# A change to a kernel

A Trainium2 kernel in Tile. Each change is traced through the code before it is run; then its result is given, and at the end why.

## The inputs

From the reference program:

~~~python
kernel_name = 'mk_conv_seq_d2_conv_nhwc96_6575f0'
~~~

The reference program's inputs, by name, type and shape:

~~~text
x: float32 [4, 128, 96, 96]
L0_conv_g_w: float32 [64, 128]
L0_conv_g_b: float32 [64]
L0_conv_theta_w: float32 [64, 128]
L0_conv_theta_b: float32 [64]
L0_conv_phi_w: float32 [64, 128]
L0_conv_phi_b: float32 [64]
L0_conv_W_w: float32 [128, 64]
L0_conv_W_b: float32 [128]
L0_conv_bn_gamma: float32 [128]
L0_conv_bn_beta: float32 [128]
L0_conv_bn_mean: float32 [128]
L0_conv_bn_var: float32 [128]
L1_conv_g_w: float32 [64, 128]
L1_conv_g_b: float32 [64]
L1_conv_theta_w: float32 [64, 128]
L1_conv_theta_b: float32 [64]
L1_conv_phi_w: float32 [64, 128]
L1_conv_phi_b: float32 [64]
L1_conv_W_w: float32 [128, 64]
L1_conv_W_b: float32 [128]
L1_conv_bn_gamma: float32 [128]
L1_conv_bn_beta: float32 [128]
L1_conv_bn_mean: float32 [128]
L1_conv_bn_var: float32 [128]
~~~

## The kernel

This version passes the check below. Parts that the changes do not touch are left out, as marked.

~~~python
from contextlib import ExitStack
import concourse.bass as bass
import concourse.tile as tile
from concourse import mybir
from concourse.bass import ts
from concourse.masks import make_identity
from concourse._compat import with_exitstack
F32 = mybir.dt.float32
I32 = mybir.dt.int32
AF = mybir.ActivationFunctionType
ALU = mybir.AluOpType
AX = mybir.AxisListType
PSUM = bass.MemoryType.PSUM
P = 128
B, C, CI, H, W = 4, 128, 64, 96, 96
HW = H * W
NK = (H // 2) * (W // 2)
QT = 512
NQ = HW // QT
KT = 128
NKT = NK // KT
GT = 6
CC = 4 * W
# ... lines 24 to 28 left out
PT = 2 * QT
NP = HW // PT
KB = 2
NB = NKT // KB
FIRST = 7
NU = 4
UB = 3
UN = 4 * W
UK = UN // 4
TB = NKT // 2
STEPS = (8, 9, 11, 12, 14, 17, 20, 23)
THETAS = 6
ALONE = (1, 10)
LOADS = (4, 12)
# ... lines 43 to 49 stand in the diff
NORM, PROJECT = (1, 11), (3, 13)
PREPARE = (1, 4, 10)
SQ = 32
EXPS = 5
WARM = (5, 3)
CYCLE = 2 * NB
ORDER = ((0, 0), (1, 0), (0, 1), (2, 0), (1, 1), (3, 0), (2, 1), (3, 1))
# ... lines 57 to 62 stand in the diff
    nc = tc.nc
    const = ctx.enter_context(tc.tile_pool(name="const", bufs=1))
    prep = ctx.enter_context(tc.tile_pool(name="prep", bufs=1))
    xp = ctx.enter_context(tc.tile_pool(name="xp", bufs=3))
    kvp = ctx.enter_context(tc.tile_pool(name="kvp", bufs=2))
    work = ctx.enter_context(tc.tile_pool(name="work", bufs=2))
    rowp = ctx.enter_context(
        tc.tile_pool(name="rowp", bufs=2, space=bass.MemoryType.DRAM)
    )
    ps_sc = ctx.enter_context(tc.tile_pool(name="ps_sc", bufs=2, space=PSUM))
    ps_av = ctx.enter_context(tc.tile_pool(name="ps_av", bufs=1, space=PSUM))
    ps_misc = ctx.enter_context(tc.tile_pool(name="ps_misc", bufs=2, space=PSUM))
# ... lines 75 to 77 left out
    ident = const.tile([P, P], F32, name="ident")
    make_identity(nc, ident)
    eps = const.tile([P, 1], F32, name="eps")
    nc.vector.memset(eps, BN_EPS)
    nshift = const.tile([P, 1], F32, name="nshift")
    nc.vector.memset(nshift, -SHIFT)
    ones = const.tile([P, CI], F32, name="ones")
    nc.vector.memset(ones, 1.0)
    extra = len(ORDER) * NP + 1
    notes = const.tile([P, extra + 2, 2], F32, name="notes")
    nc.vector.memset(notes, 0.0)
    square_rows = const.tile([SQ, P], F32, name="square_rows")
    stage = const.tile([P, NK], F32, name="stage")
    pooled = const.tile([P, UB * UK], F32, name="pooled")
    pooled_g = const.tile([P, 2, UB * UK], F32, name="pooled_g")
    sums = [const.tile([P, 2, UN], F32, name=f"sums_{i}") for i in range(2)]
    parts = const.tile([P, SQ], F32, name="parts")
    nc.vector.memset(parts, 1.0)
    limits = const.tile([P, 2], F32, name="limits")
    for i, limit in enumerate((SUM_MAX, 1.0 / SUM_MIN)):
# ... lines 98 to 101 left out
    def slice_of(n):
        used[0] += n
        return spare[:, used[0] - n : used[0]]
    def load_part(b, xt, i, n):
        src = x[b].rearrange("c h w -> c (h w)")
        nc.sync.dma_start(out=xt[:, ts(i, HW // n)], in_=src[:, ts(i, HW // n)])
    def load_x(b, n=6):
        xt = new_x(b)
        for i in range(n):
            load_part(b, xt, i, n)
        return xt
    def as_row(src):
        return src.rearrange("(o c) -> o c", o=1)
    def transposed(src, rows, cols, name, ps=None):
        if ps is None:
            ps = ps_misc.tile([P, QT], F32, tag="misc", name=f"{name}_ps")
        nc.tensor.transpose(ps[:cols, :rows], src, ident[:rows, :rows])
        t = const.tile([cols, rows], F32, name=name)
        nc.vector.tensor_copy(t, ps[:cols, :rows])
        return t
    def turned(dst, src):
        squares = [(i, j) for i in range(src.shape[0] // SQ) for j in range(src.shape[1] // SQ)]
        def step(some):
            for i, j in some:
                nc.vector.transpose(dst[ts(j, SQ), ts(i, SQ)], src[ts(i, SQ), ts(j, SQ)])
        return [lambda n=n: step(squares[n : n + 4]) for n in range(0, len(squares), 4)]
    class Layer:
        def __init__(self, l, p):
            self.l, self.p, self.col = l, p, {}
        def load_gphi(self, engines):
            self.gphi_nat = prep.tile([2 * CI, C], F32, tag="gphi_nat", name=f"gphi_nat_{self.l}")
            for i, key in enumerate(("g", "phi")):
                engines[i].dma_start(out=self.gphi_nat[ts(i, CI), :], in_=self.p[f"{key}_w"])
        def load_theta(self, engine):
            self.theta_nat = prep.tile([CI, C], F32, tag="theta_nat", name=f"theta_nat_{self.l}")
            engine.dma_start(out=self.theta_nat, in_=self.p["theta_w"])
        def load_W(self, engine):
            self.W_nat = slice_of(CI)
            engine.dma_start(out=self.W_nat, in_=self.p["W_w"])
            self.g_b = slice_of(CI)
            engine.dma_start(out=self.g_b, in_=self.p["g_b"].partition_broadcast(C))
        def make_std(self):
            self.std = prep.tile([C, 1], F32, name=f"std_{self.l}")
            nc.scalar.activation(self.std, self.col["bn_var"], AF.Sqrt, bias=eps)
        def make_gphi(self):
# ... lines 147 to 154 stand in the diff
        def steps_gphi(self):
            self.gphi = const.tile([C, 2 * CI], F32, name=f"gphiT_{self.l}")
            return turned(self.gphi, self.gphi_nat)
        def steps_mixed(self):
            low, high = slice(0, CI), slice(CI, P)
            g, phi = slice(0, CI), slice(CI, 2 * CI)
            m = self.mixed = const.tile([P, 7, CI], F32, name=f"mixed_{self.l}")
            w, theta = self.gphi, self.theta
            sub, add = nc.vector.tensor_sub, nc.vector.tensor_add
            def crossed():
                nc.scalar.copy(m[low, 3, :], theta[high])
                nc.scalar.copy(m[high, 1:3, :], w[low].rearrange("p (i c) -> p i c", i=2))
                nc.scalar.copy(m[high, 5, :], theta[low])
            def lower():
# ... lines 169 to 174 left out
            def upper():
                for i in (1, 2):
                    sub(m[high, i, :], m[high, i, :], w[high, phi])
                sub(m[high, 3, :], w[high, g], w[high, phi])
                sub(m[high, 4, :], w[high, g], theta[high])
                sub(m[high, 5, :], m[high, 5, :], theta[high])
            def crossed_again():
                nc.scalar.copy(m[high, 6, :], m[low, 6, :])
                nc.scalar.copy(m[low, 0, :], m[high, 0, :])
            def last():
                add(m[high, 6, :], m[high, 6, :], w[high, phi])
            return [crossed, lower, upper, crossed_again, last]
        def steps_theta(self):
# ... lines 188 to 242 stand in the diff
            self.begin("scale")
            ps = self.pss[0][:, :2]
            for h in range(2):
                nc.tensor.matmul(
                    ps[ts(h, CI), :], lhsT=ones[:CI, :], rhs=self.total[:CI, :],
                    start=True, stop=True,
                )
            nc.vector.reciprocal(self.alpha, ps)
# ... lines 251 to 259 stand in the diff
            def step():
                self.begin(f"half_{k}")
# ... lines 262 to 268 stand in the diff
                    own, other = self.own(l)
                    nc.vector.scalar_tensor_tensor(
                        self.V[other, :], self.pss[l][other, :CI], -0.5, ident[other, other],
                        op0=ALU.mult, op1=ALU.add,
                    )
            return step
        def whole(self, k, c):
            def step():
                cols = ts(1, CI)
                for first in range(2):
                    for l in range(2):
                        own, other = self.own(l)
                        Xt, V = self.X[l][other, :], self.V[other, :]
                        rows, lhsT, rhs = ((own, Xt, V), (other, V, Xt))[first]
                        nc.tensor.matmul(
                            self.pss[1 - l][rows, cols], lhsT=lhsT, rhs=rhs, start=True, stop=True
                        )
                for l in range(2):
                    nc.scalar.activation(
                        self.X[l], self.pss[1 - l][:, cols], AF.Identity, scale=2.0 * c
                    )
            return step
        def product(self, name, rhs, take):
            def step():
                self.begin(name)
# ... lines 294 to 300 stand in the diff
                    take(l, self.pss[l][:CI, :CI])
            return step
        def residual(self):
# ... lines 304 to 321 stand in the diff
                self.square, rest, big, rest, op0=ALU.mult, op1=ALU.mult
            )
            nc.vector.tensor_reduce(self.total[:, :1], self.square, AX.X, ALU.add)
            nc.vector.tensor_scalar(
                notes[:, extra, :1], self.total[:, :1], self.own_alpha,
                SUM_MAX / RESIDUAL / big, ALU.mult, ALU.mult,
# ... lines 328 to 335 stand in the diff
                )
        def steps(self):
            low, todo = NEWTON_LOW, []
            for k in range(NEWTON):
# ... lines 340 to 363 stand in the diff
        nc.vector.memset(rows, 0.0)
        for i, (w, key) in enumerate(wanted):
            n = w.p[key].shape[0]
            engine.dma_start(
                out=rows[i : i + 1, :].rearrange("o (h n) -> o h n", n=n),
                in_=as_row(w.p[key]).unsqueeze(1).to_broadcast([1, C // n, n]),
            )
        def make():
            cols = const.tile([C, SQ], F32, name=f"cols_{name}")
            for step in turned(cols, rows):
                step()
            for i, (w, key) in enumerate(wanted):
                w.col[key] = cols[:, i : i + 1]
        return make
    def two_banks(name):
        return [ps_misc.tile([P, QT], F32, tag="misc", name=f"{name}_{i}") for i in range(2)]
    def crosswise(part, take):
        def half(step):
            for c in range(2):
                for i in range(2):
                    out, lhsT, rhs = part(i, ts(i ^ step, CI), c)
                    nc.tensor.matmul(out, lhsT=lhsT, rhs=rhs, start=step == 0, stop=step == 1)
        return (lambda: half(0)), (lambda: half(1)), take
    class Block:
        def __init__(self, xt, w, store, name):
            self.xt, self.w, self.store, self.name = xt, w, store, name
            self.whole, self.gphi = False, stage
        def begin_keys(self):
# ... lines 392 to 395 left out
            if not self.whole:
                self.thetas = rowp.tile([P, HW // 2], F32, tag="thetas", name=f"thetas_{name}")
        def keys_of(self, k, c, h):
            if self.whole:
# ... lines 400 to 404 left out
        def chunk(self, k, rows):
            first, height, left, width = ((0, 8, 0, 64), (8, 8, 0, 64), (0, 16, 64, 32))[k % 3]
# ... lines 407 to 417 left out
        def products(self, k, ps, upper=True, lower=True):
# ... lines 419 to 421 left out
            cols = slice(0 if upper else QT // 2, QT if lower else QT // 2)
# ... lines 423 to 477 left out
        def square(self, i, k):
# ... lines 479 to 484 left out
    class Unit:
# ... lines 486 to 497 left out
        def pixels(self, j, rows):
            halves = self.blk.xt[rows, :].rearrange("p (c n) -> p c n", c=2)
# ... lines 500 to 528 left out
        def both(self, *some):
            self.pss = two_banks(f"unit_ps_{self.name}")
            self.A, self.B = (ps[:, :UN] for ps in self.pss)
            for c in range(2):
                for bank, (lhsT, rhs) in zip(self.pss, some):
                    nc.tensor.matmul(
                        bank[ts(c, CI), :UN], lhsT=lhsT, rhs=rhs[:, c, :], start=True, stop=True
                    )
# ... lines 537 to 550 left out
        def split_sum(self):
            for i in range(2):
                cols = ts(i, UN // 2)
                nc.scalar.copy(self.s[:, 5, cols], self.pss[i][:, cols])
        def second(self):
# ... lines 556 to 597 left out
        def sixth_sum(self):
            bias = self.blk.w.col["theta_b"]
# ... lines 600 to 612 left out
        def seventh_sum(self):
            bias = self.blk.w.col["theta_b"]
# ... lines 615 to 629 left out
        def pool(self, side, j, i):
            to = pooled if side else pooled_g[:, self.u % 2, :]
            nc.vector.tensor_reduce(
                to[:, ts(j, UK)].rearrange("p (h w) -> p h w", w=W // 2),
                self.s[:, i, :].rearrange("p (h a w b) -> p h w a b", a=2, b=2, w=W // 2),
                AX.XY,
                ALU.max,
            )
        def pools(self):
# ... lines 639 to 642 left out
            ] + (
                [(23, lambda: self.square(0)), (24, lambda: self.square(1))] if self.u % 2 else []
            ) + ([(23, self.centring), (26, self.spread)] if self.u == 0 else [(24, self.spread)])
        def centring(self):
            centre = self.blk.centre
            nc.vector.tensor_reduce(centre[:CI, :], pooled[:CI, :], AX.X, ALU.add)
            nc.vector.tensor_scalar(
                centre[:CI, :], centre[:CI, :], -1.0 / (UB * UK), None, ALU.mult
            )
        def spread(self):
            src = pooled.rearrange("p (b k) -> p b k", k=32)
            planes = self.blk.planes().rearrange("p i (t k) -> p i t k", k=KT)
            if self.u == 0:
                nc.scalar.copy(self.blk.centre[CI:, :], self.blk.centre[:CI, :])
            dst = planes[:, :, :, ts(self.u, 32)]
            nc.scalar.activation(dst[:, 0], src, AF.Identity, bias=self.blk.centre)
            for h in range(2):
                nc.scalar.copy(dst[ts(1 - h, CI), 1], dst[ts(h, CI), 0])
        def mix(self):
            self.pss = two_banks(f"mix_ps_{self.name}")
            for c in range(2):
# ... lines 664 to 670 stand in the diff
            self.mixed_g = stage[:, 2 * UN : 2 * UN + 2 * UB * UK]
            for side in range(2):
                nc.scalar.copy(
                    self.mixed_g[:, ts(side, UB * UK)], self.pss[side][:, : UB * UK]
                )
        def square(self, c):
            src = self.mixed_g[ts(c, CI), :].rearrange("p (b k) -> p b k", k=32)
            for i in range(CI // 32):
                nc.vector.transpose(
                    self.blk.gT[ts(self.u - 1 + c, 32), :, ts(i, 32)], src[ts(i, 32)]
                )
    class Pair:
        def __init__(self, blk, p, number):
            self.blk, self.p, self.number = blk, p, number
            self.name = f"{blk.name}_{p}"
# ... lines 686 to 691 stand in the diff
            return full.rearrange("p (r n) -> p r n", r=2)[:, :, ts(self.p, QT)]
        def theta(self, ps):
            for h in range(2):
                nc.tensor.matmul(
                    ps[ts(h, CI), :], lhsT=self.blk.w.theta,
                    rhs=self.runs(self.blk.xt)[:, h, :], start=True, stop=True,
                )
        def load_theta(self):
            self.th = work.tile([P, QT], F32, tag="theta", name=f"theta_{self.name}", bufs=2)
            nc.sync.dma_start(out=self.th, in_=self.blk.thetas[:, ts(self.p, QT)])
        def theta_alone(self):
            pss = two_banks(f"theta_ps_{self.name}")
            def make():
                for c in range(2):
                    for r in range(2):
                        nc.tensor.matmul(
                            pss[r][ts(c, CI), :], lhsT=self.blk.w.theta[ts(r, CI), :],
                            rhs=self.runs(self.blk.xt)[ts(r, CI), c, :],
# ... lines 710 to 715 left out
        def take_theta(self, ps):
            if self.number == 2:
                self.th = slice_of(QT)
            else:
                self.th = work.tile([P, QT], F32, tag="theta", name=f"theta_{self.name}", bufs=2)
            nc.scalar.activation(self.th, ps, AF.Identity, bias=self.blk.w.col["theta_b"])
        def scores(self, k, rowwise=False):
            ps = ps_sc.tile([P, PT], F32, tag="sc", name=f"sc_{self.name}_{k}")
# ... lines 724 to 739 left out
        def values(self, k):
# ... lines 741 to 750 left out
            if k == NKT - 1 and not self.last:
                self.halves = work.tile([P, PT], F32, tag="halves", name=f"halves_{self.name}")
                nc.scalar.copy(self.halves, self.av)
        def last_denominators(self):
            n = QT // 2
            self.rc = self.sum[:, :QT]
            own, other = self.rc[:, :n], self.rc[:, n:]
# ... lines 758 to 769 left out
            for k in range(n // P):
                cols = ts(k, P)
# ... lines 772 to 779 left out
        def folds(self):
            low, high, n = slice(0, CI), slice(CI, P), QT // 2
            quads = [(i, i ^ 1, i % 2) for i in range(P // SQ)]
            folded = lambda: self.sum[:, :n]
            def cross():
                self.turned = work.tile(
# ... lines 786 to 789 left out
            def add():
                for h in range(2):
                    nc.gpsimd.dma_start(
                        out=self.turned[ts(h, CI)], in_=self.sum[ts(h, CI), ts(h, QT)],
                        accum_op=ALU.add,
# ... lines 795 to 800 left out
            def add_again():
                for i, j, k in quads:
                    nc.gpsimd.dma_start(
                        out=folded()[ts(i, SQ)], in_=self.turned[ts(i, SQ), ts(k, n)],
                        accum_op=ALU.add,
                    )
            def turn():
                turned, m = self.turned[:, :n], n // SQ
# ... lines 809 to 812 left out
                both = work.tile([P, 2, SQ], F32, tag="both", name=f"both_{self.name}", bufs=1)
# ... lines 814 to 831 left out
        def turn(self, h):
            if h == 0:
                self.turned = work.tile(
# ... lines 835 to 837 left out
            nc.vector.tensor_reduce(
                parts[:, ts(h, QT // SQ)],
                self.turned.rearrange("p (b k) -> p b k", k=SQ), AX.X, ALU.add,
            )
        def invert(self):
            four = square_rows.rearrange("p (k q) -> p k q", q=SQ)
            both = work.tile([P, 2, SQ], F32, tag="both", name=f"both_{self.name}", bufs=1)[:SQ]
            for k in range(P // SQ):
                nc.vector.transpose(four[:, k, :], parts[ts(k, SQ), :])
            nc.vector.tensor_reduce(
                both[:, 0, :], four.rearrange("p k q -> p q k"), AX.X, ALU.add
            )
            nc.vector.reciprocal(both[:, 1, :], both[:, 0, :])
            nc.vector.tensor_reduce(notes[:SQ, self.number, :], both, AX.X, ALU.add)
            self.rc = self.halves[:, QT:]
            rows = stage[CI : CI + 4, : QT // 2]
            nc.sync.dma_start(
                out=rows.rearrange("r (b k) -> r b k", k=SQ), in_=both[:, 1, :]
            )
            for i in range(4):
                nc.sync.dma_start(
                    out=self.rc[ts(i // 2, CI), ts(i % 2, QT // 2)],
                    in_=rows[i : i + 1, :].unsqueeze(1).to_broadcast([1, CI, QT // 2]),
                )
        def add_halves(self):
            self.y = self.halves[:, :QT]
            if self.number < late:
                nc.gpsimd.dma_start(out=self.y, in_=self.halves[:, QT:], accum_op=ALU.add)
            else:
                nc.vector.tensor_add(self.y, self.y, self.halves[:, QT:])
        def normalise(self):
            nc.vector.tensor_mul(self.y, self.y, self.rc)
        def multiply(self):
            self.pss = two_banks(f"W_ps_{self.name}")
            n = QT // 2
            if self.folded:
# ... lines 874 to 905 stand in the diff
                        out=here[CI:, :, ts(c, n)],
                        in_=self.y[ts(c, CI), :].rearrange("p (h n) -> p h n", h=2),
                        accum_op=ALU.add,
                    )
            elif self.number < late:
                for h in range(2):
                    nc.scalar.activation(
                        self.halves[:, ts(h, QT)], self.pss[h], AF.Identity,
                        bias=self.blk.w.shift,
                    )
                nc.gpsimd.dma_start(
                    out=here, in_=self.halves.rearrange("p (r n) -> p r n", r=2),
                    accum_op=ALU.add,
                )
            else:
                for h in range(2):
                    dst = here[:, h, :]
                    nc.vector.scalar_tensor_tensor(
                        dst, self.pss[h], self.blk.w.shift, dst, op0=ALU.add, op1=ALU.add
                    )
                self.put()
        def put(self):
            if self.blk.store is not None:
                nc.sync.dma_start(out=self.runs(self.blk.store), in_=self.runs(self.blk.xt))
        def finish(self, check, result):
            n = QT // 2
            good = check()
            y = work.tile([P, PT], F32, tag="halves", name=f"halves_{self.name}")
            for i in range(2):
                rows = [slice(r, r + 1) for r in range(2)] if i == 0 else [slice(0, 2)]
                for r in rows:
                    here = [t.rearrange("p (r n) -> p r n", r=2)[:, r, ts(i, n)] for t in (y, self.av)]
                    rc = self.rc[:, ts(i, n)].unsqueeze(1).to_broadcast([P, r.stop - r.start, n])
                    nc.vector.tensor_mul(*here, rc)
            last = ps_sc.tile([P, PT], F32, tag="sc", name=f"W_ps_{self.name}")
            pss = [[last[:, ts(h, QT)] for h in range(2)], two_banks(f"W_ps_{self.name}")]
            def part(full, i):
                return self.runs(full)[:, :, ts(i, n)]
            nc.tensor.matmul(
                pss[1][1][:, :n], lhsT=ident, rhs=part(self.blk.xt, 1)[:, 1, :],
                start=True, stop=False,
            )
            for i in range(2):
                for r in range(2):
                    for c in range(2):
# ... lines 951 to 957 stand in the diff
            result(good)
            for i in range(2):
                here = part(self.blk.xt, i)
                for h in range(2):
                    dst, ps = here[:, h, :], pss[i][h][:, :n]
                    if i and h:
                        nc.scalar.activation(dst, ps, AF.Identity, bias=self.blk.w.shift)
                    else:
                        nc.vector.scalar_tensor_tensor(
                            dst, ps, self.blk.w.shift, dst, op0=ALU.add, op1=ALU.add
                        )
                nc.sync.dma_start(out=part(self.blk.store, i), in_=here)
    def thetas(both):
        pss = two_banks(f"theta_ps_{both[0].name}")
        def part(i, rows, c):
            pair = both[i]
            return (
                pss[i][ts(c, CI), :], pair.blk.w.theta[rows, :],
                pair.runs(pair.blk.xt[rows, :])[:, c, :],
            )
        def take():
            for i in range(2):
                both[i].take_theta(pss[i])
        return crosswise(part, take)
    ws = [Layer(l, p) for l, p in enumerate(layers)]
    ws[0].load_gphi((nc.scalar, nc.sync))
    xs = {0: load_x(0, 12)}
    ws[0].load_theta(nc.scalar)
    first_cols = columns(
        [(ws[0], "theta_b"), (ws[0], "bn_var"), (ws[1], "bn_var")], "first", nc.scalar,
# ... lines 988 to 990 left out
    rest = ("bn_gamma", "bn_beta", "bn_mean", "W_b")
    other_cols = columns(
        [(w, key) for w in ws for key in rest] + [(ws[1], "theta_b")], "other", nc.sync
# ... lines 994 to 1002 left out
    def begin(n):
        blocks[n].begin_keys()
# ... lines 1005 to 1007 left out
    total = len(pairs) * NB
# ... lines 1009 to 1017 left out
    for step in ws[0].steps_theta():
# ... lines 1019 to 1023 left out
    for j in range(1, FIRST):
# ... lines 1025 to 1037 left out
        for i, k in {2: [(0, 0)], 3: [(0, 1)], 4: [(0, 2)], 5: [(0, 3)], 6: [(1, 0), (1, 1)]}.get(j, []):
            b0.square(i, k)
        if j == 1:
            for w in ws:
# ... lines 1042 to 1044 left out
    after = {8: [other_cols]}
    def then(t, step):
        after[t] = after.get(t, []) + [step]
    fold = Fold()
    made = {}
    def part(w, what, i):
        if i == 0:
            made[w.l, what] = getattr(w, f"steps_{what}")()
        made[w.l, what][i]()
    def parts_of(w, what, times):
        for i, t in enumerate(times):
# ... lines 1056 to 1076 stand in the diff
    def later(t, step):
        tails.setdefault(t, []).append(step)
    for n in range(1, len(blocks)):
        first = (n - 1) * NP * NB // CYCLE * CYCLE
        later(first, lambda n=n: set_x(n))
        later(first + STEPS[3], lambda n=n: begin(n))
        for u in range(NU):
            unit, cycle = Unit(blocks[n], u), first + u * CYCLE
            units[n, u] = unit
            for i, t in enumerate(STEPS):
                assert cycle + t not in stages
                stages[cycle + t] = (unit, i)
            for i, step in unit.build() + unit.pools():
                later(cycle + i, step)
    for n in range(1, len(blocks)):
        for u in (1, 3):
            mixes[(n - 1) * NP * NB // CYCLE * CYCLE + u * CYCLE + MIX] = (n, u)
    loads = {
        6 * CYCLE + 7 + i // 2 * CYCLE + i % 2 * 7: (2, i) for i in range(6)
    } | {
        14 * CYCLE + 14 + (i + 1) // 2 * CYCLE - i % 2 * 7: (3, i) for i in range(6)
    }
    ends = {
        1: (1,), total - 3: (NKT - 8,), total - 2: (NKT - 7,), total - 1: (NKT - 6, NKT - 5),
        total: range(NKT - 4, NKT),
    }
    def is_free(t):
        q, s = 2 * (t // CYCLE), t % CYCLE
        return not (
# ... lines 1106 to 1131 stand in the diff
        even, odd = pairs[q : q + 2] if t < total else (None, None)
        first, second, take = None, *pending
        pending = (None, None)
        if t == 1:
            first = lambda: pairs[0].values(0)
        unit, stage_of = stages.get(t, (None, None))
        assert unit is None or (t not in keys and second is None)
        if t in keys:
            n, i = keys[t]
            first, *pending = blocks[n].chunks(i)
        elif unit:
            first, take = unit.steps[stage_of]
            second = unit.split_rest if stage_of == 0 else None
        elif t in mixes:
            second, take = units[mixes[t]].mix, units[mixes[t]].take_mix
        elif t == THETAS:
            first, *pending = thetas(pairs[1:3])
        elif 0 < q < NP - 1 and s in ALONE:
            second, take = pairs[q + 1 + ALONE.index(s)].theta_alone()
        elif t == total - 1:
            second, take = even.multiply, even.add
        elif gone and s in PROJECT:
# ... lines 1154 to 1162 stand in the diff
                gone = pairs[q - 2 : q]
            if s == 0 and q < late:
                for pair, at in zip((even, odd), FOLDS):
                    for i, step in zip(at, pair.folds()):
                        later(t + i, step)
            for i, at in enumerate(LOADS):
                if s == at and NP - 1 <= q < len(pairs) - 1 - i:
                    pairs[q + 1 + i].load_theta()
            if q == late and s == DRAIN:
                nc.gpsimd.drain()
            if t in loads:
                b, i = loads[t]
# ... lines 1175 to 1177 left out
        for i in range(KB):
            if t < total:
                pairs[now].scores(j * KB + i, rowwise=stage_of == 0 and i == 1)
            if i == 0 and first:
                first()
        if second:
            second()
        for i in range(KB):
            if t < total:
                pairs[now].add_up(j * KB + i)
            if i == (stage_of == 0) and take:
                take()
        if t < 2:
            b0.batch(FIRST - 2 + t)
        if t - 2 in keys and t < NB:
            b0.batch(keys[t - 2][1])
        if t:
            before, j = divmod(t - 1, NB)
            for k in ends.get(t, range(j * KB, (j + 1) * KB)):
                pairs[before].values(k)
        if t < total:
# ... lines 1199 to 1204 stand in the diff
                sooner = q == late and i == 0
                if sooner and s in (SOON, SOON + 1):
                    pair.turn(s - SOON)
                if s == (SOON + 2 if sooner else HALVES[i]):
                    pair.add_halves()
                if sooner and s == SOON + 2:
# ... lines 1211 to 1217 stand in the diff
        for i, k in squares.get(t, []):
            b0.square(i, k)
        for step in tails.pop(t, []):
            step()
        for step in after.pop(t, []):
            step()
    assert not after and not tails
    good = const.tile([P, 2], F32, name="good")
    def check():
        ps = ps_sc.tile([P, PT], F32, tag="sc", name="good_ps")[:1, :1]
        nc.vector.tensor_reduce(good, notes.rearrange("p n w -> p w n"), AX.X, ALU.add)
# ... lines 1229 to 1238 left out
def general_blocks(ctx: ExitStack, tc: tile.TileContext, x: bass.AP, layers, out: bass.AP):
    nc = tc.nc
    const = ctx.enter_context(tc.tile_pool(name="const", bufs=1))
    prep = ctx.enter_context(tc.tile_pool(name="prep", bufs=2))
    xp = ctx.enter_context(tc.tile_pool(name="xp", bufs=2))
    yp = ctx.enter_context(tc.tile_pool(name="yp", bufs=1))
    kvp = ctx.enter_context(tc.tile_pool(name="kvp", bufs=2))
    work = ctx.enter_context(tc.tile_pool(name="work", bufs=3))
# ... lines 1247 to 1249 left out
    ps_misc = ctx.enter_context(tc.tile_pool(name="ps_misc", bufs=1, space=PSUM))
    ident = const.tile([P, P], F32, name="ident")
    make_identity(nc, ident)
    eps = const.tile([P, 1], F32, name="eps")
    nc.vector.memset(eps, BN_EPS)
    def load_x(b):
        xt = xp.tile([C, HW], F32, tag="x", name=f"x_{b}")
        src = x[b].rearrange("c h w -> c (h w)")
# ... lines 1258 to 1268 left out
        ps = ps_misc.tile([P, QT], F32, tag="misc", name=f"{name}_ps")
# ... lines 1270 to 1273 left out
    def load_layer(l, p):
        w = {}
        for name, pair in (("theta", ("theta", "theta")), ("gphi", ("g", "phi"))):
            nat = prep.tile([2 * CI, C], F32, tag="wnat", name=f"{name}_nat_{l}")
            bias = const.tile([2 * CI, 1], F32, name=f"{name}_b_{l}")
# ... lines 1279 to 1289 left out
        nc.scalar.activation(std, var, AF.Sqrt, bias=eps)
        inv = const.tile([C, 1], F32, name=f"inv_{l}")
        nc.vector.reciprocal(inv, std)
        nc.vector.tensor_mul(inv, inv, gamma)
        shift = const.tile([C, 1], F32, name=f"shift_{l}")
        nc.vector.tensor_sub(shift, W_b, mean)
        nc.vector.scalar_tensor_tensor(shift, shift, inv, beta, op0=ALU.mult, op1=ALU.add)
        w["shift"] = shift
        W_nat = prep.tile([C, CI], F32, tag="Wnat", name=f"W_nat_{l}")
        nc.gpsimd.dma_start(out=W_nat, in_=p["W_w"])
        W_bn = prep.tile([C, CI], F32, tag="Wbn", name=f"W_bn_{l}")
# ... lines 1301 to 1344 left out
    def stage1(xt, w, phis, name):
# ... lines 1346 to 1349 left out
            ps = ps_misc.tile([P, QT], F32, tag="misc", name=f"theta_ps_{name}")
            nc.tensor.matmul(ps, lhsT=w["theta"], rhs=xt, start=True, stop=True)
            nc.scalar.activation(th, ps, AF.Identity, bias=w["theta_b"])
        def pair(a, c):
# ... lines 1354 to 1371 left out
            ps = ps_misc.tile([P, QT], F32, tag="misc", name=f"m_ps_{name}")
# ... lines 1373 to 1375 left out
        steps = {0: theta}
# ... lines 1377 to 1381 left out
        steps[n] = negmax
        steps[n + 2] = row
        return th, steps
    def finish(av, xt, w, dst, store, name):
# ... lines 1386 to 1392 left out
            ps = ps_misc.tile([P, QT], F32, tag="misc", name=f"W_ps_{name}")
            nc.tensor.matmul(ps, lhsT=w["W"], rhs=y, start=True, stop=True)
# ... lines 1395 to 1399 left out
        steps = {i: (lambda i=i: recip(i)) for i in range(QT // P)}
# ... lines 1401 to 1428 left out
    def block(xt, w, yt, store, name):
        gphi, phi1, gT = keys_and_values(xt, w, name)
        phis = (phi1, gphi)
        th, first = stage1(xt[:, ts(0, QT)], w, phis, f"{name}_0")
        run(first)
        ending = {}
        for i in range(NQ):
# ... lines 1436 to 1438 left out
            if i + 1 < NQ:
                nxt, steps = stage1(xt[:, ts(i + 1, QT)], w, phis, f"{name}_{i + 1}")
                hooks.append(steps)
            av = stage2(th, phi1, gT, hooks, tag)
            if yt is not None:
                dst, to = yt[:, ts(i, QT)], None
            else:
                dst = work.tile([C, QT], F32, tag="out", name=f"out_{tag}")
# ... lines 1447 to 1450 left out
    xt = load_x(0)
    ws = [load_layer(l, p) for l, p in enumerate(layers)]
    for b in range(B):
# ... lines 1454 to 1457 left out
        xt = nxt
def nonlocal_blocks(tc: tile.TileContext, x: bass.AP, layers, out: bass.AP):
    with tc.tile_pool(name="flag", bufs=1) as pool:
# ... lines 1461 to 1489 left out
~~~

## The check

Each version is built for the chip and then run in the instruction-level simulator with its race detector on. The run must end, and the outputs must be finite and agree with the reference within bounds. A version can fail by a data race, a semaphore race, a deadlock, NaN or inf, wrong values, a read of memory that it has not written, or a refusal by the build. The simulator fills memory that was never written with NaN and refuses most reads of bytes that still belong to an earlier tile. Tile gives a tile its slot at its first write; tiles of one tag take their slots in the order in which the code first writes them, while other ready work may be reordered; a deadlock over slots is found when the kernel is built.

## Change 1, to the kernel above

~~~diff
--- before.py
+++ after.py
@@ -43,7 +43,6 @@
 STORE = 3
 DRAIN = 15
 MIX = 22
-APART = (6, 15)
 FOLDS = (8, 9, 11, 12, 15), (17, 18, 20, 21, 24)
 HALVES = (11, 1)
 SOON = 8
@@ -57,6 +56,7 @@
 SHIFT = 35.0
 SUM_MIN, SUM_MAX = 1e-20, 1e30
 NEWTON, NEWTON_LOW = 14, 2.0**-20
+NEWTONS = (16, 18, 22, 25, 34, 36, 43, 52, 54, 58, 61, 70, 72, 79, 82, 88, 90)
 RESIDUAL, GROWTH = 4e-12, 16384.0
 @with_exitstack
 def shifted_blocks(ctx: ExitStack, tc: tile.TileContext, x: bass.AP, layers, out: bass.AP, flag):
@@ -147,8 +147,7 @@
             self.gphi = transposed(self.gphi_nat, 2 * CI, C, f"gphiT_{self.l}")
         def make_scale(self):
             self.W_bn = slice_of(CI)
-            self.ends = const.tile([C, 2], F32, name=f"ends_{self.l}")
-            self.inv = self.ends[:, 0:1]
+            self.inv = prep.tile([C, 1], F32, name=f"inv_{self.l}")
             nc.vector.reciprocal(self.inv, self.std)
             nc.vector.tensor_mul(self.inv, self.inv, self.col["bn_gamma"])
             nc.vector.tensor_scalar(self.W_bn, self.W_nat, self.inv, None, ALU.mult)
@@ -188,55 +187,53 @@
             self.theta = const.tile([C, CI], F32, name=f"thetaT_{self.l}")
             return turned(self.theta, self.theta_nat)
         def steps_W(self):
-            self.make_scale()
-            return turned_twice(self, self.W_bn) + [self.make_shift]
+            W = self.W = const.tile([2 * CI, C], F32, name=f"WT_{self.l}")
+            both = lambda: nc.scalar.copy(W[CI:, :], W[:CI, :])
+            return [self.make_scale] + turned_later(W[:CI, :], self) + [both, self.make_shift]
         def make_shift(self):
             nc.vector.tensor_mul(self.g_b, self.g_b, self.W_bn)
             through = prep.tile([C, 1], F32, name=f"through_{self.l}")
             nc.vector.tensor_reduce(through, self.g_b, AX.X, ALU.add)
-            shift = self.ends[:, 1:2]
+            shift = const.tile([C, 1], F32, name=f"shift_{self.l}")
             nc.vector.tensor_sub(shift, self.col["W_b"], self.col["bn_mean"])
             nc.vector.scalar_tensor_tensor(
                 shift, shift, self.inv, self.col["bn_beta"], op0=ALU.mult, op1=ALU.add
             )
             nc.vector.tensor_add(shift, shift, through)
             self.shift = shift
-        def split_ends(self):
+        def split_shift(self):
             self.upper, self.lower = (
-                const.tile([C, 2], F32, name=f"ends_{self.l}_{i}") for i in range(2)
+                const.tile([C, 1], F32, name=f"shift_{self.l}_{i}") for i in range(2)
             )
             for i, both in enumerate((self.upper, self.lower)):
                 for h in range(2):
-                    nc.scalar.copy(both[ts(h, CI), :], self.ends[ts(i, CI), :])
-    def turned_twice(layer, src):
-        W = layer.W = const.tile([2 * CI, C], F32, name=f"WT_{layer.l}")
-        return turned(W[:CI, :], src) + [lambda: nc.scalar.copy(W[CI:, :], W[:CI, :])]
+                    nc.scalar.copy(both[ts(h, CI), :], self.shift[ts(i, CI), :])
+    def turned_later(dst, layer):
+        made = []
+        def step(n):
+            if not made:
+                made.extend(turned(dst, layer.W_bn))
+            made[n]()
+        return [lambda n=n: step(n) for n in range(2)]
     class Fold:
         def __init__(self):
-            self.raw = slice_of(P)
             self.X = [slice_of(CI) for _ in range(2)]
             self.V, self.rest, self.square = (slice_of(CI) for _ in range(3))
             self.B = [slice_of(CI) for _ in range(2)]
-            self.M, self.M_bn = slice_of(CI), slice_of(CI)
             self.alpha, self.own_alpha, self.total = slice_of(2), slice_of(1), slice_of(2)
             for l, w in enumerate(ws):
-                w.fold = const.tile([P, 2, CI], F32, name=f"fold_{l}")
+                w.B = const.tile([P, CI], F32, name=f"BT_{l}")
         def own(self, l):
             return ts(l, CI), ts(1 - l, CI)
-        def steps_raw(self):
-            return [step for l, w in enumerate(ws) for step in turned(self.raw[ts(l, CI)], w.W_nat)]
-        def keys_side(self):
-            for l, w in enumerate(ws):
-                for h in range(2):
-                    nc.scalar.copy(w.fold[ts(h, CI), 0, :], self.raw[ts(l, CI), :CI])
-        def squares(self):
-            for l, w in enumerate(ws):
-                A = w.W_nat[:CI, :]
-                nc.vector.tensor_tensor(self.square[:CI, :], A, A, op=ALU.mult)
-                nc.vector.tensor_reduce(
-                    self.total[:CI, l : l + 1], self.square[:CI, :], AX.X, ALU.add
-                )
-                nc.scalar.copy(self.X[l][ts(1 - l, CI), :], A)
+        def left(self, l):
+            return ws[l].W[ts(l, CI), :CI]
+        def right(self, l):
+            return ws[l].W[ts(l, CI), CI:]
+        def squares(self, l):
+            A = ws[l].W_bn[:CI, :]
+            nc.vector.tensor_tensor(self.square[:CI, :], A, A, op=ALU.mult)
+            nc.vector.tensor_reduce(self.total[:CI, l : l + 1], self.square[:CI, :], AX.X, ALU.add)
+            nc.scalar.copy(self.X[l][ts(1 - l, CI), :], A)
         def begin(self, name):
             self.pss = two_banks(f"fold_ps_{name}")
         def scale(self):
@@ -251,9 +248,9 @@
         def init(self):
             for l in range(2):
                 own, other = self.own(l)
-                for rows, src in ((own, self.raw[own, :CI]), (other, self.X[l][other, :])):
-                    nc.vector.tensor_scalar(
-                        self.X[l][rows, :], src, self.alpha[rows, l : l + 1], None, ALU.mult
+                for rows, src in ((own, self.left(l)), (other, self.X[l][other, :])):
+                    nc.scalar.activation(
+                        self.X[l][rows, :], src, AF.Identity, scale=self.alpha[rows, l : l + 1]
                     )
                 nc.scalar.copy(self.own_alpha[own, :], self.alpha[own, l : l + 1])
         def half(self, k):
@@ -262,7 +259,7 @@
                 for l in range(2):
                     own, other = self.own(l)
                     nc.tensor.matmul(
-                        self.pss[l][other, :CI], lhsT=self.raw[own, :CI], rhs=self.X[l][own, :],
+                        self.pss[l][other, :CI], lhsT=self.left(l), rhs=self.X[l][own, :],
                         start=True, stop=True,
                     )
                 for l in range(2):
@@ -294,7 +291,7 @@
                 for l in range(2):
                     own = ts(l, CI)
                     nc.tensor.matmul(
-                        self.pss[l][:CI, :CI], lhsT=self.X[l][own, :], rhs=rhs()[own, :],
+                        self.pss[l][:CI, :CI], lhsT=self.X[l][own, :], rhs=rhs(l),
                         start=True, stop=True,
                     )
                 for l in range(2):
@@ -304,18 +301,18 @@
             cols = ts(1, CI)
             for l, w in enumerate(ws):
                 nc.tensor.matmul(
-                    self.pss[l][ts(l, CI), cols], lhsT=w.W_nat[:CI, :], rhs=self.B[l][:CI, :],
+                    self.pss[l][ts(l, CI), cols], lhsT=w.W_bn[:CI, :], rhs=self.B[l][:CI, :],
                     start=True, stop=True,
                 )
             for l in range(2):
                 own = ts(l, CI)
-                nc.vector.tensor_sub(self.rest[own, :], self.raw[own, CI:], self.pss[l][own, cols])
+                nc.vector.tensor_sub(self.rest[own, :], self.right(l), self.pss[l][own, cols])
         def first(self, l, ps):
-            nc.vector.tensor_copy(self.B[l][:CI, :], ps)
+            nc.scalar.copy(self.B[l][:CI, :], ps)
         def mended(self, l, ps):
             nc.vector.tensor_add(self.B[l][:CI, :], self.B[l][:CI, :], ps)
             for h in range(2):
-                nc.scalar.copy(ws[l].fold[ts(h, CI), 1, :], self.B[l][:CI, :])
+                nc.scalar.copy(ws[l].B[ts(h, CI), :], self.B[l][:CI, :])
         def note(self):
             rest, big = self.rest, 2.0**40
             nc.vector.scalar_tensor_tensor(
@@ -328,8 +325,7 @@
             )
         def note_growth(self):
             for l, w in enumerate(ws):
-                B = w.fold[:, 1, :]
-                nc.vector.tensor_tensor(self.square, B, B, op=ALU.mult)
+                nc.vector.tensor_tensor(self.square, w.B, w.B, op=ALU.mult)
                 nc.vector.tensor_reduce(self.total[:, :1], self.square, AX.X, ALU.add)
                 nc.vector.tensor_scalar(
                     notes[:, extra + l, 1:], self.total[:, :1], 1.0 / SUM_MIN / GROWTH, None, ALU.mult
@@ -340,24 +336,15 @@
                 c = 2.0 / (1.0 + low * (2.0 - low))
                 low *= c * (2.0 - low)
                 todo += [self.half(k), self.whole(k, c)]
-            right = lambda: self.raw[:, CI:]
-            todo += [self.product("first", right, self.first), self.residual]
-            todo += [self.product("mended", lambda: self.rest, self.mended), self.residual]
+            rest = lambda l: self.rest[ts(l, CI), :]
+            todo += [self.product("first", self.right, self.first), self.residual]
+            todo += [self.product("mended", rest, self.mended), self.residual]
             return todo
         def together(self):
             self.begin("together")
             nc.tensor.matmul(
                 self.pss[0][:1, :1], lhsT=ones[:, :1], rhs=ones[:, :1], start=True, stop=True
             )
-        def steps_last(self):
-            w = ws[1]
-            def both():
-                nc.scalar.copy(self.M[:CI, :], ident[:CI, :CI])
-                for step in turned(self.M[CI:, :], self.B[1][:CI, :]):
-                    step()
-            def scaled():
-                nc.vector.tensor_scalar(self.M_bn, self.M, w.inv, None, ALU.mult)
-            return [self.note, self.note_growth, both, scaled] + turned_twice(w, self.M_bn)
     def columns(wanted, name, engine, rows=None):
         if rows is None:
             rows = prep.tile([SQ, C], F32, name=f"rows_{name}")
@@ -664,7 +651,7 @@
                 for side in range(2):
                     nc.tensor.matmul(
                         self.pss[side][ts(c, CI), : UB * UK],
-                        lhsT=self.blk.w.fold[ts(side, CI), 0, :],
+                        lhsT=self.blk.w.W[ts(side, CI), :CI],
                         rhs=pooled_g[ts(side, CI), c, :], start=True, stop=True,
                     )
         def take_mix(self):
@@ -686,6 +673,11 @@
             self.es = {}
             self.last = number == len(ORDER) * NP - 1
             self.folded = not blk.whole and number < late
+        def weights(self, h, c):
+            rows = ts(h, CI)
+            if self.blk.whole:
+                return self.blk.w.W[rows, ts(c, CI)]
+            return self.blk.w.B[rows, :] if c else ident[rows, rows]
         def runs(self, full):
             if self.blk.whole:
                 return full[:, ts(self.p, PT)].rearrange("p (r n) -> p r n", r=2)
@@ -874,32 +866,30 @@
                 for c in range(2):
                     for h in range(2):
                         nc.tensor.matmul(
-                            self.pss[h][ts(c, CI), :n], lhsT=self.blk.w.fold[ts(h, CI), 1, :],
+                            self.pss[h][ts(c, CI), :n], lhsT=self.blk.w.B[ts(h, CI), :],
                             rhs=self.y[ts(h, CI), ts(c, n)], start=True, stop=True,
                         )
                 return
             for c in range(2):
                 for h in range(2):
                     nc.tensor.matmul(
-                        self.pss[h][ts(c, CI), :], lhsT=self.blk.w.W[ts(h, CI), ts(c, CI)],
+                        self.pss[h][ts(c, CI), :], lhsT=self.weights(h, c),
                         rhs=self.y[ts(h, CI), :], start=True, stop=True,
                     )
+        def add_top(self):
+            here, top = self.runs(self.blk.xt), self.halves[:, QT:]
+            nc.scalar.activation(top, self.y, AF.Identity, bias=self.blk.w.upper)
+            for h in range(2):
+                nc.gpsimd.dma_start(
+                    out=here[:CI, h, :], in_=top[ts(h, CI), :], accum_op=ALU.add
+                )
         def add(self):
             here = self.runs(self.blk.xt)
             w, n = self.blk.w, QT // 2
             if self.folded:
-                top = self.halves[:, QT:]
-                nc.scalar.activation(
-                    top, self.y, AF.Identity, bias=w.upper[:, 1:], scale=w.upper[:, :1]
-                )
-                for h in range(2):
-                    nc.gpsimd.dma_start(
-                        out=here[:CI, h, :], in_=top[ts(h, CI), :], accum_op=ALU.add
-                    )
                 for h in range(2):
                     nc.scalar.activation(
-                        self.y[:, ts(h, n)], self.pss[h][:, :n], AF.Identity,
-                        bias=w.lower[:, 1:], scale=w.lower[:, :1],
+                        self.y[:, ts(h, n)], self.pss[h][:, :n], AF.Identity, bias=w.lower
                     )
                 for c in range(2):
                     nc.gpsimd.dma_start(
@@ -951,7 +941,7 @@
                         for h in range(2):
                             nc.tensor.matmul(
                                 pss[i][h][ts(c, CI), :n],
-                                lhsT=self.blk.w.W[ts(h, CI), ts(c, CI)],
+                                lhsT=self.weights(h, c),
                                 rhs=y[ts(h, CI), r * QT + i * n : r * QT + (i + 1) * n],
                                 start=r == 0 and not (i and h), stop=r == 1,
                             )
@@ -1056,21 +1046,17 @@
             then(t, lambda i=i: part(w, what, i))
     for i, step in enumerate(ws[0].steps_mixed()):
         then(3 + i, step)
-    parts_of(ws[0], "W", (11, 12, 13, 17))
+    parts_of(ws[0], "W", (9, 9, 10, 12, 17))
+    parts_of(ws[1], "W", (9, 10, 11, 13, 28))
     then(9, lambda: ws[1].load_gphi((nc.sync, nc.sync)))
     then(9, lambda: ws[1].load_theta(nc.sync))
-    for i, step in enumerate(fold.steps_raw()):
-        then(16 + i, step)
-    then(20, fold.keys_side)
-    then(20, fold.squares)
+    for l in range(2):
+        then(12 + l, lambda l=l: fold.squares(l))
+        then(38 + l, ws[l].split_shift)
     slow = [CYCLE + i // len(PREPARE) * CYCLE + PREPARE[i % len(PREPARE)] for i in range(11)]
     parts_of(ws[1], "gphi", slow[:4])
     parts_of(ws[1], "theta", slow[4:6])
     parts_of(ws[1], "mixed", slow[6:])
-    then(30, ws[1].make_scale)
-    then(32, ws[1].make_shift)
-    for i, w in enumerate(ws):
-        then(38 + i, w.split_ends)
     keys = {3 * j: (0, FIRST + j) for j in range(NB - FIRST)}
     squares = {0: [(1, 2)], 1: [(1, 3)], 5: [(2, k) for k in range(4)]}
     stages, tails, mixes, units = {}, {}, {}, {}
@@ -1106,26 +1092,17 @@
             t in stages or t in mixes or t in keys or t - 1 in keys or t in (THETAS, THETAS + 1)
             or (0 < q < NP - 1 and s in ALONE) or (q and s in PROJECT)
         )
-    firsts, middles, closes = {}, {}, {}
-    todo, t = fold.steps(), CYCLE + 4
-    middles[t], closes[t] = fold.scale, fold.init
-    while todo:
-        t += 1
-        if is_free(t):
-            middles[t] = todo.pop(0)
-            if t % CYCLE in APART:
-                t += 1
-                assert is_free(t)
-                firsts[t] = todo.pop(0)
-            else:
-                closes[t] = todo.pop(0)
-    assert t < (NP + 2) * NB + 4
+    firsts, closes = {15: fold.scale}, {15: fold.init}
+    todo = [None] + fold.steps()
+    for t in NEWTONS:
+        assert is_free(t) and t not in firsts
+        firsts[t], closes[t] = todo.pop(0), todo.pop(0) if todo else None
+    assert not todo and t < (NP + 2) * NB + 3
     while not is_free(t + 1):
         t += 1
     firsts[t + 1] = fold.together
-    for i, step in enumerate(fold.steps_last()):
-        then(t + 2 + i, step)
-    assert t + i + 3 < min(loads)
+    then(t + 2, fold.note)
+    then(t + 3, fold.note_growth)
     gone, pending = [], (None, None)
     for t in range(total + 1):
         q, s = 2 * (t // CYCLE), t % CYCLE
@@ -1154,9 +1131,9 @@
             pair = gone[PROJECT.index(s)]
             second, take = pair.multiply, pair.add
             later(t + STORE, pair.put)
-        if t in firsts or t in middles:
+        if t in firsts:
             assert first is None and second is None
-            first, second = firsts.get(t), middles.get(t)
+            first = firsts[t]
         if t < total:
             now, j = divmod(t, NB)
             if s == 0 and q:
@@ -1199,6 +1176,8 @@
             for i, pair in enumerate(gone):
                 if s == NORM[i]:
                     pair.normalise()
+                if s == NORM[i] + 1 and pair.folded:
+                    pair.add_top()
             for i, pair in enumerate((even, gone[1] if gone else None)):
                 if pair is None:
                     continue
@@ -1211,7 +1190,7 @@
                     pair.invert()
             if q == late and s == 15:
                 even.normalise()
-        if t in closes:
+        if closes.get(t):
             closes[t]()
         if t == total - 1:
             odd.last_denominators()
~~~

### Trace

Step 1. Hunks in order.
- Constants: `APART` goes; `NEWTONS`, 17 cycle numbers, comes.
- `make_scale`/`make_shift`: `ends` becomes `inv` in `prep` and `shift` in `const`, each [C,1].
- `steps_W` now serves both layers. `turned_later` transposes `W_bn` lazily; `split_shift` replaces `split_ends`.
- `Fold`: `raw`, `M`, `M_bn` go. `left`/`right` read `W`; `squares(l)` reads `W_bn`; `w.B` replaces `w.fold`.
- `init`, `half`, `product`, `residual`, `mended`, `note_growth` follow the new operands; `first` moves to ScalarE; `steps_last` goes.
- `mix`, `weights`, `multiply` and `finish` change their `lhsT`. `add_top` is split from `add`.
- Schedule: W parts at 9 to 28, squares at 12 and 13, scale/init at 15, Newton by `NEWTONS`. An assert against `min(loads)` goes.

Step 2. Does the pairing consume exactly the steps? `fold.steps()` has 14·2 + 4 = 32 entries, and 33 with `None`. Sixteen trips pop 32; trip 17 (t=90) pops the last, and `if todo else None` guards the second pop. The trips are t=16 (None, half 0), t=18 (whole 0, half 1), ..., t=82 (whole 13, product first), t=88 (residual, product mended), t=90 (residual, None). `if i == 0 and first` skips None, and `if closes.get(t)` skips None. `assert not todo` holds, and 90 < 11·9+3 = 102.

Step 3. Is every listed t free? NKT is 18, NB 9, CYCLE 18. Unit stages of block 1 are 8,9,11,12,14,17,20,23 plus 0, 18, 36, 54; block 2 starts at 72, giving 80,81,83,84,86,89,92. Mixes are 40 and 76. `ALONE` gives 19,28,37,46,55,64; `PROJECT` gives 21,31,39,49,57,67,75,85. None of the 17 collides. t=15 meets no stage, keys entry or pending step. t=91 has q=10 and s=1, so it is free for `together`.

Step 4. Are operands written before being read? `after[8]` makes `bn_gamma`. `after[9]` runs layer 0 `make_scale`, its first transpose, then layer 1 `make_scale`. `turned_later` touches `layer.W_bn` only inside `step`, after `make_scale` set it. `W_bn` is [128,64], so `turned` makes 8 squares in two steps, matching `range(2)`. The steps are scale, two turns, both, shift: five, against `(9, 9, 10, 12, 17)` and `(9, 10, 11, 13, 28)`. `W[CI:]` of layer 1 is copied at 13. `squares` runs at 12 and 13, `scale` at 15 reads both columns of `total`, and `init` at the close of 15 reads `left(l)`. The `W_nat` load and `make_std` of layer 1 are in lines left out. The old `steps_raw` and `make_scale` first read layer 1's `W_nat` at 18 and its `std` at 30, so these times alone do not show their place before 9. Every `then` from `parts_of` onward is printed and none loads `W_nat`, so the load sits in earlier setup.

Step 5. Are the new ACT and PE operands legal? In `init`, `left(l)` lies on partitions `own`, as do `X[l][own]` and `alpha[own]`; a per-partition `scale` is one of the forms the Trainium skill's ScalarE page gives. `first` copies PSUM to SBUF on ScalarE, which may read PSUM. `ident[rows, rows]` is a 64×64 identity on the partitions of `rhs=self.y[ts(h, CI), :]`. `rhs(l)` yields [64,64] on partitions `own`, as does `lhsT`. `residual` uses `W_bn[:CI,:]` with `B[l][:CI,:]`, both from partition 0.

Step 6. Can the two misc banks deadlock? `half` at the close of 16 runs `self.begin`, which takes both misc slots; `whole` at 18 still writes `self.pss[1 - l][rows, cols]`. Between them the stage at 17 wants new misc tiles. From 25 to 34 the stages 26,27,29,30,32, `theta_alone` at 28 and `multiply` at 31 queue the same way. Those first writes cannot start until `whole` and its activation finish. What does `whole` need? Only `X`, from `init` or the previous `whole`, and `V`, from `half`'s vector instruction. No stage output feeds either, and `whole` makes no first write of a tile. It is therefore ready work that may be moved ahead of the blocked stage matmuls. Score tiles come from `ps_sc` and do not need misc. The last holds, 82 to 88 and 88 to 90, have the same shape: `residual` reads `B`, `W_bn` and `W`. No cycle forms, though everything hangs on that reordering.

Step 7. Can a bank conflict arise in these longer holds? The matmuls of `whole` write columns 64:128 of banks whose columns 0:64 the vector engine reads. Tile orders any same-bank pair of engines within a tensor. Every group is a single `start=True, stop=True`, so clearing bits harms no open sum.

Step 8. Do spare slices outlive their memory? `slice_of` demand falls by 256 columns. If spare shares memory with later loads, as the removed assert suggests, the limit is `min(loads)` = 115. The last spare readers are `note` at 92 and `note_growth` at 93. Later readers use `w.W`, `w.B`, `shift`, `upper` and `lower`, all const tiles.

Step 9. Is `add_top` placed right? Pair 9, the earliest that can be folded if block 0 is whole, normalises at s=11 (t=101), runs `add_top` at 102 and `multiply` at 103. `top` is `halves[:, QT:]`, last read by `normalise` as `self.rc`, and `normalise` precedes `add_top`. `add` overwrites `self.y` only after `add_top` and `multiply` read it, and Tile tracks that. The accumulating DMAs go to `here[:CI]` and `here[CI:]`, disjoint rows. `w.B` is complete at 88 and `split_shift` at 39.

Step 10. Are the values the same? Before, top was `inv · A·g`; now `mix` uses A already scaled by `inv`, and only the bias remains. `B` becomes lower scaled W times the inverse of scaled A, so `[I; B]` times the mixed values equals scaled W times g. `finish` and late `multiply` take `ident` and `B`, replacing the old `M_bn`. `make_shift` still folds `g_b` through `W_bn`. Scaling may alter conditioning, but the residual and growth notes still feed `check`.

Step 11. Weighing. No certain fault appears. The riskiest new access is `whole` writing misc banks held across other stages; `Xt, V = self.X[l][other, :], self.V[other, :]` closes it, since nothing there waits on a blocked stage. The remaining doubts are a slot deadlock at build and the unseen early loads of layer 1. The forecast is a pass.

Verdict before the run: it passes the check (chance of passing: 73 in 100).

### Result

The version deadlocked.

~~~text
DeadlockException: Deadlock detected!
Tile unit_ps_1_0_0_0_916 (needed by I-918, InstMatmult from kernel.py::521) is waiting for a slot of tag 'misc' of pool 'ps_misc' (bufs=2); all of that tag's slots are held by fold_ps_half_0_0_901, fold_ps_half_0_1_902.
If the tiles on a line above must be live at the same time, raise bufs= for their tag or give some of them another tag.
  line 1464, in kernel: with _tile.TileContext(nc) as tc:
~~~

## Trying a fix

Both `misc` slots belong to `fold_ps_half_0_0` and `fold_ps_half_0_1`; matmul I-918 needs one for `unit_ps_1_0_0_0`. The leading `None` in `todo` puts `half(0)` in `closes[16]` and `whole(0, c)` in `firsts[18]`. The unit stage at 17 (0 + 17 from `STEPS`) calls `both`, hence `two_banks`, between them. The slots come free only after `whole` and its activations, which stand behind I-918 in code order. Step 6 saw this hold and trusted that `whole` would be moved ahead; the build did not do so. Every later gap in `NEWTONS` has such a hold, for `product` and `residual` too. A repair must let each pair open and end its banks within one free cycle. Dropping `None` does that for all; the 32 steps then need 16 cycles.

~~~diff
--- before.py
+++ after.py
@@ -57,5 +57,5 @@
 SUM_MIN, SUM_MAX = 1e-20, 1e30
 NEWTON, NEWTON_LOW = 14, 2.0**-20
-NEWTONS = (16, 18, 22, 25, 34, 36, 43, 52, 54, 58, 61, 70, 72, 79, 82, 88, 90)
+NEWTONS = (16, 18, 22, 25, 34, 36, 43, 52, 54, 58, 61, 70, 72, 79, 82, 88)
 RESIDUAL, GROWTH = 4e-12, 16384.0
 @with_exitstack
@@ -1094,5 +1094,5 @@
         )
     firsts, closes = {15: fold.scale}, {15: fold.init}
-    todo = [None] + fold.steps()
+    todo = fold.steps()
     for t in NEWTONS:
         assert is_free(t) and t not in firsts
~~~

Each `half` or `product` becomes `first` of a free cycle, and its `whole` or `residual` the close of that cycle. No printed misc user stands between them, so code order alone frees the banks. Sixteen trips consume 32 steps, ending at 88. Cycle 89 is a stage, so `together` falls at 90, `note` at 91 and `note_growth` at 92. The remaining risk is a second fault in unseen setup or in the rescaled fold; a pass is likely. Chance of passing: 82 in 100.

The patched version passed the check.

The run confirms that closing each pair inside one cycle cures the deadlock; it timed nothing, and the patched version was not run on a chip. "A repair must let each pair open and end its banks within one free cycle" is stricter than the rule: a pair may also be split, as the earlier loop did at an `APART` cycle, if no other `misc` claim is written between its two steps. The patch gives up the spread of each pair over two listed cycles; other hunks are not proven singly.

## Why change 1 failed

The deciding rule is Tile's: a slot returns only after all accessors of its tile, and `whole` is one, because it calls no `begin` and writes `self.pss[1 - l][rows, cols]`. Which internal ordering kept `whole` behind is not shown. The earlier loop ran each pair within one free t, or at an `APART` t and t+1 with `assert is_free(t)`, so no claim fell between.

On a chip. The build stops while the instructions are being ordered, so no program exists and nothing reaches a chip.

The trace in hindsight. Step 6 went wrong. It found the right hold and the stage at 17, then closed with "It is therefore ready work that may be moved ahead of the blocked stage matmuls." That turned "may be reordered" into a promise that a tile's last users will be brought forward past a blocked claim. The removed lines, which kept each pair adjacent and asserted `is_free(t)` for the split ones, pointed the other way. Step 6 repeats the wrong close for 82 to 88 and 88 to 90.

Step 11 carries the error into the weighing: that `whole` waits on nothing from a blocked stage does not close the risk, because an ordering can still keep `whole`, which has yet to finish with the slots, behind the blocked stage that needs them. Step 3 checked only that the listed cycles were free, not the cycles between them. Step 7 reasons about long holds that the build did not accept; in the patched version they are gone. The counts in steps 2, 3 and 8 hold for the version traced; in the patched version sixteen cycles take 32 steps, and the notes move to 91 and 92.

To carry over. When a schedule change pulls apart two steps that share tiles, list every claim on that tag written between the first write and the last use; if the held tiles leave such a claim no slot and the last use stands behind it in a fixed engine order, as inside `tc.manual_schedule`, expect a slot deadlock and do not count on reordering to bring the last use forward.
